# A change to a kernel

A Trainium2 kernel in raw Bass. Each change is traced through the code before it is run; then its result is given, and at the end why.

## The inputs

From the reference program:

~~~python
kernel_name = 'mk_decoder_postln_d1_seqx_r4_68b6b9'
~~~

The reference program's inputs, by name, type and shape:

~~~text
x: float32 [16, 112, 256]
ctx_1024: float32 [16, 375, 256]
L0_attn_ln0_w: float32 [256]
L0_attn_ln0_b: float32 [256]
L0_attn_ln1_w: float32 [4, 256]
L0_attn_ln1_b: float32 [4, 256]
L0_attn_ln2_w: float32 [4, 256]
L0_attn_ln2_b: float32 [4, 256]
L0_attn_time_decay: float32 [4, 256]
L0_attn_time_first: float32 [4, 256]
L0_attn_tmk: float32 [4, 256]
L0_attn_tmv: float32 [4, 256]
L0_attn_tmr: float32 [4, 256]
L0_attn_Wk: float32 [4, 256, 256]
L0_attn_Wv: float32 [4, 256, 256]
L0_attn_Wr: float32 [4, 256, 256]
L0_attn_Wo: float32 [4, 256, 256]
L0_attn_cmk: float32 [4, 256]
L0_attn_cmr: float32 [4, 256]
L0_attn_Wck: float32 [4, 1024, 256]
L0_attn_Wcv: float32 [4, 256, 1024]
L0_attn_Wcr: float32 [4, 256, 256]
L0_xattn_Wq: float32 [256, 256]
L0_xattn_bq: float32 [256]
L0_xattn_Wk: float32 [256, 256]
L0_xattn_bk: float32 [256]
L0_xattn_Wv: float32 [256, 256]
L0_xattn_bv: float32 [256]
L0_xattn_Wp: float32 [256, 256]
L0_xattn_bp: float32 [256]
L0_ffn_w_router: float32 [256, 8]
L0_ffn_w_gating: float32 [256, 8]
L0_ffn_w_gate: float32 [8, 256, 1024]
L0_ffn_w_up: float32 [8, 256, 1024]
L0_ffn_w_down: float32 [8, 1024, 256]
~~~

## The kernel

This version passes the check below. Parts that the changes do not touch are left out, as marked.

~~~python
from contextlib import ExitStack
import concourse.bass as bass
from concourse import mybir
from concourse.alu_op_type import AluOpType as ALU
FP32 = mybir.dt.float32
F32R = mybir.dt.float32r
ACT = mybir.ActivationFunctionType
AX = mybir.AxisListType
P = 128
B, T, C = 16, 112, 256
L, F = 4, 1024
CB = C // P
G = 4
GROUPS = B // G
STEPS = L * GROUPS
T1 = T + 1
EPS = 1e-5
NEVER = -1e38
MOST = 24.0
UNIT = -0.5 / C
# ... lines 21 to 25 left out
S = 375
STILES = 3
ST = S // STILES
CG = 2
H, D = 16, 16
E = 8
FB = F // P // 2
WH = 2 * CB * FB * P + FB * C
GATE_TEMP = 0.1
N = B * T
TILES = N // P
# ... lines 37 to 63 left out
def rwkv_phase(nc, g, io):
    ctx = ExitStack()
    with ctx:
        def sb(name, shape, dt=FP32):
            return ctx.enter_context(nc.sbuf_tensor(name, shape, dt))
        def sem(name):
            return ctx.enter_context(nc.semaphore(name))
        x = g["x"]
        ident = g["ident"]
# ... lines 73 to 79 left out
        eps, most = sb("eps", [P, 1]), sb("most", [P, 1])
        xn = {1: sb("xn1", [T, G, C]), 2: sb("xn2", [T, G, C])}
        st = {k: sb(f"st{k}", [T, G // 2, 6]) for k in (0, 1, 2)}
        moments = {k: st[k][:].rearrange("p i (e n) -> p (i e) n", n=3) for k in (0, 1, 2)}
        mean = {k: moments[k][:, :, 1] for k in (0, 1, 2)}
        m2 = {k: moments[k][:, :, 2] for k in (0, 1, 2)}
        lnv = {k: sb(f"lnv{k}", [T, G]) for k in (0, 1, 2)}
        y0 = {k: sb(f"y0{k}", [T, G]) for k in (0, 1, 2)}
        yy = {k: sb(f"yy{k}", [T, G]) for k in (0, 1, 2)}
        rstd = {k: sb(f"rstd{k}", [T, G]) for k in (0, 1, 2)}
        shift = sb("shift", [T, G])
# ... lines 91 to 103 left out
        lnden, rec = e2b[:, :, :, 1:T1], e1b[:, :, :, 1:T1]
# ... lines 105 to 110 left out
        pair = [ctx.enter_context(nc.psum_tensor(f"pair{i}", [P, 2, 512], FP32)) for i in range(4)]
# ... lines 112 to 114 left out
        w_in = {n: sem("w_in_" + n) for n in ("k", "v", "r", "o", "cr", "cv")}
        stage_in, whi_ready, wlo_ready = sem("stage_in"), sem("whi_ready"), sem("wlo_ready")
        const_set = sem("const_set")
        lnstat = {k: sem(f"lnstat{k}") for k in (0, 1, 2)}
        lnlog = {k: sem(f"lnlog{k}") for k in (0, 1, 2)}
        lny0 = {k: sem(f"lny0{k}") for k in (0, 1, 2)}
# ... lines 121 to 123 left out
        shift_ready = sem("shift_ready")
# ... lines 125 to 127 left out
        arg_ready, side_ready, exp_ready = sem("arg_ready"), sem("side_ready"), sem("exp_ready")
# ... lines 129 to 137 left out
        HIDDEN = (1, 0, 2, 1)
# ... lines 139 to 191 left out
            def did(ins):
                ins.then_inc(dve_step, 1)
                steps[0] += 1
                return steps[0]
            def after(n):
                dve.wait_ge(dve_step, n)
            def chunk(m):
                c = m % GROUPS
                return x[:, c * G:(c + 1) * G, :]
# ... lines 201 to 206 left out
            def rsqrt(k, m):
                dve.wait_ge(lny0[k], m + 1)
                after(did(dve.tensor_tensor(yy[k][:], y0[k][:], y0[k][:], ALU.mult)))
                after(did(dve.scalar_tensor_tensor(yy[k][:], m2[k], C * EPS, yy[k][:], ALU.add, ALU.mult)))
                after(did(dve.scalar_tensor_tensor(rstd[k][:], yy[k][:], -3.0 * C, y0[k][:], ALU.add, ALU.mult)))
            def normalise(k, out, xc, done=None):
                for i in range(G):
                    last = dve.tensor_scalar(out[:, i, :], xc[:, i, :], mean[k][:, i:i + 1], rstd[k][:, i:i + 1],
                                             ALU.subtract, ALU.mult)
                    if i < G - 1 or done is None:
                        n = did(last)
                if done is not None:
                    last.then_inc(done, 1)
                return n
# ... lines 221 to 394 left out
        def _(act):
# ... lines 396 to 416 left out
            def out(m, which, dst, done, func=ACT.Copy, scale=1.0):
                act.wait_ge(kvr_done, 3 * m + which + 1)
                act.activation(dst, pair[KVR[which]][:, :, 0:G * T].rearrange("p b (g t) -> p b g t", t=T), func,
                               scale=scale).then_inc(done, 1)
# ... lines 421 to 462 left out
            def gate(m):
# ... lines 464 to 466 left out
                act.activation(cth[:], pair[3][0:T].rearrange("p i (g c) -> p (i g) c", c=C), ACT.Tanh,
                               scale=0.5).then_inc(cth_ready, 1)
# ... lines 469 to 527 left out
        def _(pe):
            pe.wait_ge(const_set, 12)
            def turn(k, m, banks):
                pe.wait_ge(xn_ready[k], m + 1)
                for b in range(CB):
                    for i in range(G):
                        ins = pe.transpose(banks[:, b, i * T:(i + 1) * T], xn[k][:, i, b * P:(b + 1) * P],
                                           ident[0:T, 0:T])
                    ins.then_inc(turned[k], 1)
# ... lines 537 to 545 left out
            def tokens_out(banks, src, w, ready, count, waits):
                for i in range(G):
                    for b in range(CB):
                        if i == 0 and b < waits:
                            pe.wait_ge(ready, count + b + 1)
                        ins = pe.matmul(banks[0:T, i // 2, (i % 2) * C:(i % 2 + 1) * C], src[:, b, i, :], w[:, b, :],
                                        start=b == 0, stop=b == CB - 1)
                return ins
            def hidden(m, j):
                banks = pair[HIDDEN[j]]
# ... lines 556 to 584 left out
            for s in range(-3, STEPS + 1):
                m = s
                if valid(m):
                    pe.wait_ge(w_in["o"], 16 * (m // GROUPS + 1))
# ... lines 589 to 592 left out
                    tokens_out(pair[0], rw[m % 2], wo, wkv_ready, m, 1).then_inc(wo_done, 1)
                m = s - 1
                if valid(m):
                    pe.wait_ge(wlo_ready, 2 * (m // GROUPS) + 2)
                    pe.wait_ge(w_in["cv"], 16 * (m // GROUPS + 1))
# ... lines 598 to 622 left out
                if valid(m):
                    pe.wait_ge(w_in["cr"], 16 * (m // GROUPS + 1))
                    if m:
                        pe.wait_ge(cq_done, 2 * m)
                    tokens_out(pair[3], mixed["cr"], wcr, mix2_ready, 4 * m, CB).then_inc(cr_done, 1)
# ... lines 628 to 638 left out
                    pe.wait_ge(relu_done, 4 * m + 1)
                    hidden(m, 3)
def attention_phase(nc, g, io):
    ctx = ExitStack()
    with ctx:
        def sb(name, shape, dt=FP32):
            return ctx.enter_context(nc.sbuf_tensor(name, shape, dt))
# ... lines 646 to 693 stand in the diff
            i, c = n % G, n // G
            return i, (c if c < GROUPS else None), (c - 1 if c else None)
# ... lines 696 to 701 stand in the diff
                pool.memset(v[i][:, :, :, P:P + 1], 1.0).then_inc(const_set, 1)
            m = mask[:].rearrange("p (a b) -> p a b", b=D)
            pool.wait_ge(mask_set, 1)
            pool.affine_select(out=m, in_=m, compare_op=ALU.is_ge, fill=0.0, base=0, pattern=[[-D, P // D], [0, D]],
                               channel_multiplier=1).then_inc(mask_set, 1)
            pool.wait_ge(mask_set, 2)
            pool.affine_select(out=m, in_=m, compare_op=ALU.is_ge, fill=0.0, base=D - 1,
                               pattern=[[D, P // D], [0, D]], channel_multiplier=-1).then_inc(mask_set, 1)
        @block.sync
        def _(sp):
# ... lines 712 to 724 stand in the diff
            load_half(sp, g["raw"][0], io, 0, 0, g["raw_in"][0])
            for j in range(2, B // CG):
                sp.wait_ge(proj_done, CG * (j - 1))
                load_context(sp, io, ct, ct_in, j)
                if j * CG % G == 0 and j * CG // G >= 2:
                    c = j * CG // G
                    sp.wait_ge(sum_done, c - 1)
                    load_x(c)
            for c in range(GROUPS):
                sp.wait_ge(x2_ready, c + 1)
                sp.dma_start(io["x2"].rearrange("(s t) c -> t s c", t=T)[:, c * G:(c + 1) * G, :],
                             x[:, c * G:(c + 1) * G, :]).then_inc(g["x2_kept"], 16)
        @block.vector
        def _(dve):
            steps = [0]
            def did(ins):
                ins.then_inc(dve_step, 1)
                steps[0] += 1
                return steps[0]
            def after(n):
                dve.wait_ge(dve_step, n)
            def chunk(c):
# ... lines 747 to 846 stand in the diff
                dve.wait_ge(g["x2t_ready"], c + 1)
                after(did(dve.tensor_copy(g["xh"][:, :, cols], g["x2t"][:, :, cols])))
                dve.tensor_tensor(g["xl"][:, :, cols], g["x2t"][:, :, cols], g["xh"][:, :, cols], ALU.subtract)\
                    .then_inc(g["xl_ready"], 1)
            def low_weights(j):
# ... lines 852 to 867 stand in the diff
                    add_input(c1)
                if i == 2 and c1 is not None:
                    q_normalise(c1)
                if i == 3 and c2 is not None:
                    add_attention(c2)
# ... lines 873 to 914 stand in the diff
                    .then_inc(g["x2t_ready"], 1)
            def high_weights(j):
                if j == 0:
# ... lines 918 to 929 stand in the diff
                if i == 0 and c1 is not None:
                    rsqrt0(1, c1)
                if i == 3 and c2 is not None:
                    rsqrt0(2, c2)
                if i == 3 and c1 is not None:
                    act.wait_ge(q_turned, CB * (c1 + 1))
                    act.activation(qt[c1 % 2][:], qbanks[:, :, 0:G * T], ACT.Copy).then_inc(qt_ready, 1)
                if n + 1 < B:
# ... lines 938 to 949 stand in the diff
            act.wait_ge(g["r_done"], 1)
# ... lines 951 to 1025 stand in the diff
                        pe.wait_ge(g["x2t_ready"], c)
# ... lines 1027 to 1036 stand in the diff
    with ctx:
        def sb(name, shape, dt=FP32):
            return ctx.enter_context(nc.sbuf_tensor(name, shape, dt))
        def sem(name):
            return ctx.enter_context(nc.semaphore(name))
        x, ident, raw, raw_in, x2_kept = g["x"], g["ident"], g["raw"], g["raw_in"], g["x2_kept"]
        eps = sb("eps4", [P, 1])
        xh, xl, xt, logit, acc = g["xh"], g["xl"], g["x2t"], g["logit"], g["acc"]
# ... lines 1045 to 1053 stand in the diff
        st, mv = sb("fst", [P, TILES, 6]), sb("fmv", [P, TILES, 2])
        lnv, y0, yy, rstd, shift = (sb(n, [P, TILES]) for n in ("flnv", "fy0", "fyy", "frstd", "fshift"))
        turned = ctx.enter_context(nc.psum_tensor("fbanks01", [P, 2, 512], FP32))
        bank = [turned[:, 0], turned[:, 1]]
        bank += [ctx.enter_context(nc.psum_tensor(f"fbank{i}", [P, 512], FP32)) for i in range(2, 8)]
        eps_set, xk_in = sem("feps_set"), sem("xk_in")
        x_turned, xt_ready, xl_ready, logit_ready = g["x2_turned"], g["x2t_ready"], g["xl_ready"], g["logit_ready"]
        larg_ready, lexp_ready, cw_ready = sem("larg_ready"), sem("lexp_ready"), sem("cw_ready")
# ... lines 1062 to 1065 left out
        lnstat, lnlog, lny0, shift_ready, out_ready, out_stored = (sem(n) for n in (
# ... lines 1067 to 1075 left out
        def tiles(c):
            return range(c * COLS // P, min((c + 1) * COLS, N) // P)
# ... lines 1078 to 1093 left out
        def _(pool):
            pool.memset(eps[:], EPS).then_inc(eps_set, 1)
        @block.sync
        def _(sp):
            load_half(sp, raw[1], io, 0, 1, raw_in[1])
            with sp.Fori(1, E) as e:
                for h in range(2):
                    sp.wait_ge(wh_ready, SPLIT_E * e - SPLIT_E + 3 * h + 3)
                    sp.wait_ge(wl_ready, SPLIT_E * e - SPLIT_E + 3 * h + 3)
                    load_half(sp, raw[h], io, e, h, raw_in[h])
            sp.wait_ge(x2_kept, 16 * GROUPS)
            sp.dma_start(xk[:], io["x2"].rearrange("(k p) c -> p k c", p=P)).then_inc(xk_in, 16)
            for c in range(GROUPS):
                k = slice(tiles(c).start, tiles(c).stop)
                sp.wait_ge(out_ready, c + 1)
                sp.dma_start(io["out"].rearrange("b t c -> (b t) c").rearrange("(k p) c -> p k c", p=P)[:, k, :],
                             acc[:, k, :]).then_inc(out_stored, 16)
            sp.wait_ge(out_stored, 16 * GROUPS)
        @block.vector
        def _(dve):
            steps = [0]
            def did(ins):
                ins.then_inc(dve_step, 1)
                steps[0] += 1
                return steps[0]
            def after(n):
                dve.wait_ge(dve_step, n)
            def split_x(c):
                cols = slice(c * G * T, (c + 1) * G * T)
                dve.wait_ge(xt_ready, c + 1)
                after(did(dve.tensor_copy(xh[:, :, cols], xt[:, :, cols])))
                dve.tensor_tensor(xl[:, :, cols], xt[:, :, cols], xh[:, :, cols], ALU.subtract).then_inc(xl_ready, 1)
            def low_weights(e, h, j):
                reached(dve, wh_ready, e * SPLIT_E + 3 * h + j + 1)
                reached(dve, down_done, e * DOWN_E + downs(h * GROUPS - GROUPS))
                dve.tensor_tensor(part(wl[h], j), part(raw[h], j), part(wh[h], j), ALU.subtract).then_inc(wl_ready, 1)
            def combine_weights():
                lf = logit[:].rearrange("p w k e -> p (w k) e")
                ct = cw[:].rearrange("p e k -> p k e")
# ... lines 1133 to 1162 left out
            def accumulate(e, t, start):
                for i, k in enumerate(tiles(t % GROUPS)):
                    if i % 2 == 0:
                        dve.wait_ge(down_done, e * DOWN_E + downs(t) + i // 2 + 1)
                    ps = bank[4 + 2 * (t % 2) + i // 2][:, (i % 2) * C:(i % 2 + 1) * C]
# ... lines 1168 to 1190 left out
            def final_stats(c):
                k = tiles(c)
                xc = xk[:, k.start:k.stop, :]
# ... lines 1194 to 1196 left out
                for i in k:
                    last = did(dve.bn_stats(st[:, i, :], xk[:, i, :]))
                after(last)
                for i in k:
                    last = dve.bn_aggr(mv[:, i, :], st[:, i, :])
# ... lines 1202 to 1227 left out
        def _(act):
# ... lines 1229 to 1265 left out
            def rsqrt0(c):
# ... lines 1267 to 1269 left out
                act.wait_ge(lnlog, c + 1)
                act.activation(y0[:, k], lnv[:, k], ACT.Exp, scale=-0.5).then_inc(lny0, 1)
            def final_norm(c):
                act.wait_ge(shift_ready, c + 1)
                for k in tiles(c):
                    ins = act.activation(acc[:, k, :], xk[:, k, :], ACT.Identity, bias=shift[:, k:k + 1],
                                         scale=rstd[:, k:k + 1])
# ... lines 1277 to 1333 left out
def build(nc, io):
    with ExitStack() as ctx:
        g = {
            "x": ctx.enter_context(nc.sbuf_tensor("x", [T, B, C], FP32)),
            "ident": ctx.enter_context(nc.sbuf_tensor("ident", [P, P], FP32)),
            "raw": [ctx.enter_context(nc.sbuf_tensor(f"raw{i}", [P, WH], FP32)) for i in range(2)],
            "ct_in": [ctx.enter_context(nc.semaphore(f"ct_in{i}")) for i in range(2)],
            "wkv_in": ctx.enter_context(nc.semaphore("wkv_in")),
            "raw_in": [ctx.enter_context(nc.semaphore(f"raw_in{i}")) for i in range(2)],
            "x2_kept": ctx.enter_context(nc.semaphore("x2_kept")),
        }
        for n in ("x2_turned", "x2t_ready", "xl_ready", "wh_ready", "wl_ready", "wrt_in", "r_done", "logit_ready"):
            g[n] = ctx.enter_context(nc.semaphore(n))
        g["stage"] = g["raw"][0][:, 0:CB * F]
        cols = CB * CG * S
# ... lines 1349 to 1351 left out
        g["xh"], g["xl"] = (ctx.enter_context(nc.sbuf_tensor(n, [P, CB, N], F32R)) for n in ("xh", "xl"))
        g["wh"], g["wl"] = ([ctx.enter_context(nc.sbuf_tensor(n, [P, WH], F32R))] for n in ("wh0", "wl0"))
        g["acc"] = ctx.enter_context(nc.sbuf_tensor("acc", [P, TILES, C], FP32))
        g["x2t"] = g["acc"][:].rearrange("p k c -> p (k c)").rearrange("p (b n) -> p b n", b=CB)
        g["wrt"] = ctx.enter_context(nc.sbuf_tensor("wrt", [P, CB, 2 * E], FP32))
        g["logit"] = ctx.enter_context(nc.sbuf_tensor("logit", [P, 2, TILES, E], FP32))
        attention_phase(nc, g, io)
        expert_phase(nc, g, io)
def lay_out(inputs):
    import numpy as np
    def rows(w):
        *lead, k, n = w.shape
        return np.ascontiguousarray(np.moveaxis(w.reshape(*lead, k // P, P, n), -3, -2))
    a = {k.removeprefix("L0_"): np.asarray(v) for k, v in inputs.items()}
    out = {"x": a["x"], "ln0_w": a["attn_ln0_w"], "ln0_b": a["attn_ln0_b"]}
    for n, name in (("k", "Wk"), ("v", "Wv"), ("r", "Wr"), ("o", "Wo"), ("ck", "Wck"), ("cr", "Wcr"), ("cv", "Wcv")):
        out["w_" + n] = rows(np.swapaxes(a["attn_" + name], -1, -2))
    prm = [a["attn_" + n] for n in ("ln1_w", "ln1_b", "tmk", "tmv", "tmr", "time_decay", "time_first", "ln2_w",
                                    "ln2_b", "cmk", "cmr")]
    out["prm"] = np.ascontiguousarray(np.stack(prm).reshape(len(prm), L, CB, P).transpose(3, 1, 2, 0))
# ... lines 1372 to 1379 stand in the diff
    return out
def kernel(**inputs):
    import concourse.bacc as bacc
    from concourse.bass_utils import run_bass_kernel_spmd
    nc = bacc.Bacc("TRN2", target_bir_lowering=False, num_devices=1)
    arrays = lay_out(inputs)
    io = {n: nc.dram_tensor(f"in_{n}", a.shape, mybir.dt.from_np(a.dtype), kind="ExternalInput").ap()
          for n, a in arrays.items()}
    io["x2"] = nc.dram_tensor("x2_kept", (N, C), FP32, kind="Internal").ap()
    io["out"] = nc.dram_tensor("out_x", (B, T, C), FP32, kind="ExternalOutput").ap()
    build(nc, io)
    r = run_bass_kernel_spmd(nc, [{f"in_{n}": a for n, a in arrays.items()}], core_ids=[0])
    return r.results[0]["out_x"]
~~~

## The check

Each version is built for the chip and then run in the instruction-level simulator with its race detector on. The run must end, and the outputs must be finite and agree with the reference within bounds. A version can fail by a data race, a semaphore race, a deadlock, NaN or inf, wrong values, a read of memory that it has not written, or a refusal by the build. The simulator fills memory that was never written with NaN and refuses most reads of bytes that still belong to an earlier tile.

## Change 1, to the kernel above

~~~diff
--- before.py
+++ after.py
@@ -646,48 +646,55 @@
         def sem(name):
             return ctx.enter_context(nc.semaphore(name))
         x, ident = g["x"], g["ident"]
-        wkv, bk, bv = g["wkv"], sb("bk", [ST, C]), sb("bv", [P, C])
-        mask = sb("mask", [P, P])
-        bvm = sb("bvm", [P, CB, P])
+        wkv, mask = g["wkv"], sb("mask", [P, P])
+        ones, onesr = sb("ones", [2, P]), sb("onesr", [2, P], F32R)
+        rows, rowm = sb("rows", [2, 3, C]), sb("rowm", [2, 3, C])
+        rowh, rowl, bias = (sb(n, [2, 3, C], F32R) for n in ("rowh", "rowl", "bias"))
+        bv = sb("bv", [P, CB, 2])
         ct = g["ct"] + [sb("ct1", [P, CB, CG * S])[:]]
         k = [sb(f"k{i}", [ST, STILES, C]) for i in range(2)]
         v = [sb(f"v{i}", [ST, STILES, CB, P + 1]) for i in range(2)]
         top, total, rec = (sb(n, [ST, STILES * H]) for n in ("top", "total", "rec"))
-        kc = sb("kc", [P, CB])
-        kvm = sb("kvm", [P, CB, P])
-        kvbd, kcbd = (sb(n, [P, 2 * G, CB, P]) for n in ("kvbd", "kcbd"))
+        kvbd = sb("kvbd", [P, 2 * G, CB, P])
+        kcm = sb("kcm", [P, 2 * G, CB, P // D])
         wq, wp = sb("wq", [P, CB, C]), sb("wp", [P, CB, C])
-        bq, bp = sb("bq", [T, C]), sb("bp", [T, C])
         eps = sb("eps3", [P, 1])
         xin = [sb(f"xin{i}", [T, G, C]) for i in range(2)]
-        st, mv = ({i: sb(f"{n}{i}", [T, G, w]) for i in (1, 2)} for n, w in (("ast", 6), ("amv", 2)))
-        lnv, y0, yy, rstd = ({i: sb(f"{n}{i}", [T, G]) for i in (1, 2)} for n in ("alnv", "ay0", "ayy", "arstd"))
+        st = {i: sb(f"ast{i}", [T, G // 2, 6]) for i in (1, 2)}
+        moments = {i: st[i][:].rearrange("p i (e n) -> p (i e) n", n=3) for i in (1, 2)}
+        mean = {i: moments[i][:, :, 1] for i in (1, 2)}
+        m2 = {i: moments[i][:, :, 2] for i in (1, 2)}
+        lnv, y0, yy, rstd, shift = ({i: sb(f"{n}{i}", [T, G]) for i in (1, 2)}
+                                    for n in ("alnv", "ay0", "ayy", "arstd", "ashift"))
         xt = sb("xt", [P, CB, G * T])
-        q = sb("q", [T, G, C])
-        qtop, qtotal, qrec = (sb(n, [T, G * H]) for n in ("qtop", "qtotal", "qrec"))
+        q = [sb(f"q{i}", [T, G, C]) for i in range(2)]
+        qtop, qtotal, qrec, drec = (sb(n, [T, G * H]) for n in ("qtop", "qtotal", "qrec", "drec"))
         qt = [sb(f"qt{i}", [P, CB, G * T]) for i in range(2)]
-        den, lnden, rden = (sb(n, [P, CB, G * T]) for n in ("den", "alnden", "rden"))
+        num = sb("num", [T, G, C])
         ot = sb("ot", [P, CB, G * T])
-        pj = sb("pj", [T, G, C])
-        proj = ctx.enter_context(nc.psum_tensor("proj", [P, STILES, 512], FP32))
+        proj = ctx.enter_context(nc.psum_tensor("proj", [P, 2 * STILES, C], FP32))
         kvp = ctx.enter_context(nc.psum_tensor("kvp", [P, 512], FP32))
         qbanks = ctx.enter_context(nc.psum_tensor("qbanks", [P, 2, 512], FP32))
         abanks = ctx.enter_context(nc.psum_tensor("abanks", [P, 2, 512], FP32))
-        wkv_in, b_in, ct_in = g["wkv_in"], sem("b_in"), g["ct_in"]
-        const_set, mask_set, bvm_ready = sem("aconst_set"), sem("mask_set"), sem("bvm_ready")
-        proj_done, kv_done = sem("proj_done"), sem("kv_done")
-        v_ready, arg_ready, exp_ready, k_ready = sem("v_ready"), sem("karg_ready"), sem("kexp_ready"), sem("k_ready")
-        kbias_done, kc_ready, bd_ready = sem("kbias_done"), sem("kc_ready"), sem("bd_ready")
-        w_in = sem("aw_in")
+        DEN = 2 * (P + 2)
+        dens = kvp[0:T, DEN:DEN + G * H]
+        wkv_in, ct_in = g["wkv_in"], g["ct_in"]
+        rows_in, bv_in, w_in = sem("rows_in"), sem("bv_in"), sem("aw_in")
+        const_set, mask_set = sem("aconst_set"), sem("mask_set")
+        bias_ready, pbias_done = sem("bias_ready"), sem("pbias_done")
+        v01_done, v2_done, proj_done, kv_done = sem("v01_done"), sem("v2_done"), sem("proj_done"), sem("kv_done")
+        v01_ready, v2_ready, den_read = sem("v01_ready"), sem("v2_ready"), sem("den_read")
+        arg_ready, exp_ready, k_ready = sem("karg_ready"), sem("kexp_ready"), sem("k_ready")
+        bd_ready = sem("bd_ready")
         xin_in = [sem(f"xin_in{i}") for i in range(2)]
         sum_done = sem("sum_done")
-        lnstat, lnlog, lny0 = ({i: sem(f"{n}{i}") for i in (1, 2)} for n in ("alnstat", "alnlog", "alny0"))
+        lnstat, lnlog, lny0, shift_ready = ({i: sem(f"{n}{i}") for i in (1, 2)}
+                                            for n in ("alnstat", "alnlog", "alny0", "ashift_ready"))
         x1_ready, x1_turned, xt_ready = sem("x1_ready"), sem("x1_turned"), sem("xt_ready")
-        q_done, qbias_done, qarg_ready, qexp_ready, q_ready = (sem(n) for n in (
-            "q_done", "qbias_done", "qarg_ready", "qexp_ready", "q_ready"))
-        q_turned, qt_ready, den_done, num_done = sem("q_turned"), sem("qt_ready"), sem("aden_done"), sem("num_done")
-        den_read, rden_ready, ot_ready = sem("den_read"), sem("rden_ready"), sem("ot_ready")
-        pj_done, pj_read, x2_ready = sem("pj_done"), sem("pj_read"), sem("x2_ready")
+        q_done, qarg_ready, qexp_ready, q_ready = (sem(n) for n in ("q_done", "qarg_ready", "qexp_ready", "q_ready"))
+        q_turned, qt_ready, num_done, o_ready = sem("q_turned"), sem("qt_ready"), sem("num_done"), sem("o_ready")
+        o_turned, ot_ready = sem("o_turned"), sem("ot_ready")
+        pj_done, x2_added, x2_ready = sem("pj_done"), sem("x2_added"), sem("x2_ready")
         dve_step = sem("adve_step")
         SLOTS = B + G
         def stage(n):
@@ -696,6 +703,7 @@
         block = ctx.enter_context(nc.Block())
         @block.gpsimd
         def _(pool):
+            pool.memset(ones[:], 1.0).then_inc(const_set, 1)
             pool.memset(eps[:], EPS).then_inc(const_set, 1)
             pool.memset(mask[:], 1.0).then_inc(mask_set, 1)
             for i in range(2):
@@ -712,13 +720,12 @@
             xv = io["x"].rearrange("b t c -> t b c")
             def load_x(c):
                 sp.dma_start(xin[c % 2][:], xv[:, c * G:(c + 1) * G, :]).then_inc(xin_in[c % 2], 16)
-            sp.dma_start(bk[:], io["bk"].partition_broadcast(ST)).then_inc(b_in, 16)
-            sp.dma_start(bv[:], io["bv"].partition_broadcast(P)).then_inc(b_in, 16)
+            for j, name in enumerate(("bk", "bq", "bp")):
+                sp.dma_start(rows[:, j, :], io[name].partition_broadcast(2)).then_inc(rows_in, 16)
+            sp.dma_start(bv[:], io["bv"]).then_inc(bv_in, 16)
             load_x(0)
             for tile, name in ((wq, "wq"), (wp, "wp")):
                 sp.dma_start(tile[:], io[name]).then_inc(w_in, 16)
-            for tile, name in ((bq, "bq"), (bp, "bp")):
-                sp.dma_start(tile[:], io[name].partition_broadcast(T)).then_inc(w_in, 16)
             load_x(1)
             load_context(sp, io, ct, ct_in, 1)
             sp.dma_start(g["wrt"][:], io["wrt"]).then_inc(g["wrt_in"], 16)
@@ -747,100 +754,94 @@
                 return x[:, c * G:(c + 1) * G, :]
             def tiles(banks):
                 return banks[0:T].rearrange("p i (g c) -> p (i g) c", c=C)
-            def over_tokens(t):
-                return t[:].unsqueeze(1).broadcast_to([T, G, C])
             def heads(t):
-                return t[:].rearrange("p t (h d) -> p (t h) d", d=D)
+                return t.rearrange("p t (h d) -> p (t h) d", d=D)
+            def head_banks(banks):
+                return banks[0:T].rearrange("p i (h d) -> p (i h) d", d=D)
             def spread(t):
                 return t[:].unsqueeze(2).broadcast_to([t.shape[0], t.shape[1], D])
+            def split_rows(j, n):
+                r = slice(j, j + n)
+                after(did(dve.tensor_copy(rowh[:, r], rows[:, r])))
+                n1 = did(dve.tensor_tensor(rowl[:, r], rows[:, r], rowh[:, r], ALU.subtract))
+                n2 = did(dve.tensor_scalar(rowm[:, r], rowh[:, r], ident[0:2, 0:1], None, ALU.mult))
+                after(max(n1, n2))
+                dve.scalar_tensor_tensor(bias[:, r], rowl[:, r], ident[0:2, 1:2], rowm[:, r], ALU.mult, ALU.add)\
+                    .then_inc(bias_ready, 1)
+            def output_bias():
+                dve.wait_ge(pbias_done, 1)
+                after(did(dve.tensor_tensor(rows[:, 2, :], kvp[0:2, 0:C], rows[:, 2, :], ALU.add)))
+                split_rows(2, 1)
             def block_diagonals(s):
                 ps = kvp[:, 0:CB * (P + 1)].rearrange("p (b n) -> p b n", b=CB)
                 o = s % (2 * G)
-                dve.wait_ge(kc_ready, s + 1)
-                if s:
-                    dve.wait_ge(bd_ready, 2 * s)
+                dve.wait_ge(kv_done, s + 1)
                 if s >= 2 * G:
                     dve.wait_ge(num_done, s // G - 1)
-                n = did(dve.tensor_tensor(kvm[:], ps[:, :, 0:P], mask[:].unsqueeze(1).broadcast_to([P, CB, P]), ALU.mult))
-                for b in range(CB):
-                    did(dve.tensor_scalar(kcbd[:, o, b, :], mask[:], kc[:, b:b + 1], None, ALU.mult))
-                after(n)
-                for b in range(CB):
-                    dve.scalar_tensor_tensor(kvbd[:, o, b, :], bvm[:, b, :], kc[:, b:b + 1], kvm[:, b, :],
-                                             ALU.mult, ALU.add).then_inc(bd_ready, 1)
+                dve.tensor_tensor(kvbd[:, o], ps[:, :, 0:P], mask[:].unsqueeze(1).broadcast_to([P, CB, P]), ALU.mult)\
+                    .then_inc(bd_ready, 1)
+                dve.tensor_tensor(kcm[:, o], ps[:, :, P:P + 1].broadcast_to([P, CB, P // D]),
+                                  mask[:, 0:P:D].unsqueeze(1).broadcast_to([P, CB, P // D]), ALU.mult)\
+                    .then_inc(bd_ready, 1)
             def k_arguments(s):
-                ks = k[s % 2]
-                dve.wait_ge(v_ready, s + 1)
+                ks = k[s % 2][:]
+                ps = heads(proj[0:ST, 0:STILES, :])
+                dve.wait_ge(proj_done, s + 1)
+                dve.wait_ge(v2_ready, s + 1)
+                after(did(dve.tensor_reduce(top[:], ps, AX.X, ALU.max)))
                 if s >= 2:
                     dve.wait_ge(kv_done, s - 1)
-                if s:
-                    dve.wait_ge(k_ready, s)
-                dve.tensor_tensor(ks[:], proj[0:ST, :, 0:C], bk[:].unsqueeze(1).broadcast_to([ST, STILES, C]),
-                                  ALU.add).then_inc(kbias_done, 1)
-                dve.wait_ge(kbias_done, s + 1)
-                after(did(dve.tensor_reduce(top[:], heads(ks), AX.X, ALU.max)))
-                dve.tensor_tensor(heads(ks), heads(ks), spread(top), ALU.subtract).then_inc(arg_ready, 1)
+                dve.tensor_tensor(heads(ks), ps, spread(top), ALU.subtract).then_inc(arg_ready, 1)
             def k_normalise(s):
-                ks = k[s % 2]
+                ks = k[s % 2][:]
                 dve.wait_ge(exp_ready, s + 1)
                 after(did(dve.tensor_reduce(total[:], heads(ks), AX.X, ALU.add)))
                 after(did(dve.reciprocal(rec[:], total[:])))
                 dve.tensor_tensor(heads(ks), heads(ks), spread(rec), ALU.mult).then_inc(k_ready, 1)
             def stats(i, c):
                 xc = chunk(c)
-                for j in range(G):
-                    n = did(dve.bn_stats(st[i][:, j, :], xc[:, j, :]))
-                after(n)
-                for j in range(G):
-                    last = dve.bn_aggr(mv[i][:, j, :], st[i][:, j, :])
-                    if j < G - 1:
-                        did(last)
-                last.then_inc(lnstat[i], 1)
-            def normalise(i, c, done):
-                xc = chunk(c)
+                for j in range(G // 2):
+                    dve.bn_stats(st[i][:, j, :], xc[:, 2 * j:2 * j + 2, :].rearrange("p g c -> p c g"))\
+                        .then_inc(lnstat[i], 1)
+            def rsqrt(i, c):
                 dve.wait_ge(lny0[i], c + 1)
                 after(did(dve.tensor_tensor(yy[i][:], y0[i][:], y0[i][:], ALU.mult)))
-                after(did(dve.scalar_tensor_tensor(yy[i][:], mv[i][:, :, 1], EPS, yy[i][:], ALU.add, ALU.mult)))
-                after(did(dve.tensor_scalar(yy[i][:], yy[i][:], -0.5, 1.5, ALU.mult, ALU.add)))
+                after(did(dve.scalar_tensor_tensor(yy[i][:], m2[i], C * EPS, yy[i][:], ALU.add, ALU.mult)))
+                after(did(dve.tensor_scalar(yy[i][:], yy[i][:], UNIT, 1.5, ALU.mult, ALU.add)))
                 after(did(dve.tensor_tensor(rstd[i][:], yy[i][:], y0[i][:], ALU.mult)))
-                for j in range(G):
-                    last = dve.tensor_scalar(xc[:, j, :], xc[:, j, :], mv[i][:, j, 0:1], rstd[i][:, j:j + 1],
-                                             ALU.subtract, ALU.mult)
-                    if j < G - 1:
-                        did(last)
-                last.then_inc(done, 1)
+                dve.scalar_tensor_tensor(shift[i][:], mean[i], -1.0, rstd[i][:], ALU.mult, ALU.mult)\
+                    .then_inc(shift_ready[i], 1)
             def add_input(c):
                 dve.wait_ge(xin_in[c % 2], 16 * (c // 2 + 1))
                 dve.tensor_tensor(chunk(c), chunk(c), xin[c % 2][:], ALU.add).then_inc(sum_done, 1)
                 dve.wait_ge(sum_done, c + 1)
                 stats(1, c)
             def q_arguments(c):
-                if c:
-                    dve.wait_ge(q_turned, CB * c)
+                qc = q[c % 2][:]
                 dve.wait_ge(q_done, c + 1)
-                dve.tensor_tensor(q[:], tiles(qbanks), over_tokens(bq), ALU.add).then_inc(qbias_done, 1)
-                dve.wait_ge(qbias_done, c + 1)
-                after(did(dve.tensor_reduce(qtop[:], heads(q), AX.X, ALU.max)))
-                dve.tensor_tensor(heads(q), heads(q), spread(qtop), ALU.subtract).then_inc(qarg_ready, 1)
+                after(did(dve.tensor_reduce(qtop[:], head_banks(qbanks), AX.X, ALU.max)))
+                if c >= 2:
+                    dve.wait_ge(o_turned, CB * (c - 1))
+                dve.tensor_tensor(heads(qc), head_banks(qbanks), spread(qtop), ALU.subtract).then_inc(qarg_ready, 1)
             def q_normalise(c):
+                qc = q[c % 2][:]
                 dve.wait_ge(qexp_ready, c + 1)
-                after(did(dve.tensor_reduce(qtotal[:], heads(q), AX.X, ALU.add)))
+                after(did(dve.tensor_reduce(qtotal[:], heads(qc), AX.X, ALU.add)))
                 after(did(dve.reciprocal(qrec[:], qtotal[:])))
-                dve.tensor_tensor(heads(q), heads(q), spread(qrec), ALU.mult).then_inc(q_ready, 1)
+                dve.tensor_tensor(heads(qc), heads(qc), spread(qrec), ALU.mult).then_inc(q_ready, 1)
+            def denominators(c):
+                dve.wait_ge(num_done, c + 1)
+                dve.reciprocal(drec[:], dens).then_inc(den_read, 1)
             def attend(c):
-                dve.wait_ge(rden_ready, c + 1)
-                after(did(dve.tensor_tensor(den[:], den[:], rden[:], ALU.mult)))
-                after(did(dve.scalar_tensor_tensor(den[:], den[:], 2.0, rden[:], ALU.subtract, ALU.mult)))
-                dve.wait_ge(num_done, c + 1)
-                after(did(dve.tensor_tensor(den[:], den[:], abanks[:, :, 0:G * T], ALU.mult)))
-                if c:
-                    dve.wait_ge(pj_done, c)
-                dve.tensor_tensor(ot[:], qt[c % 2][:], den[:], ALU.subtract).then_inc(ot_ready, 1)
+                qc = q[c % 2][:]
+                dve.wait_ge(den_read, c + 1)
+                after(did(dve.tensor_tensor(heads(num[:]), head_banks(abanks), spread(drec), ALU.mult)))
+                dve.wait_ge(q_turned, CB * (c + 1))
+                dve.tensor_tensor(qc, qc, num[:], ALU.add).then_inc(o_ready, 1)
             def add_attention(c):
                 dve.wait_ge(pj_done, c + 1)
-                dve.tensor_tensor(pj[:], tiles(abanks), over_tokens(bp), ALU.add).then_inc(pj_read, 1)
-                dve.wait_ge(pj_read, c + 1)
-                after(did(dve.tensor_tensor(chunk(c), chunk(c), pj[:], ALU.add)))
+                dve.tensor_tensor(chunk(c), chunk(c), tiles(abanks), ALU.add).then_inc(x2_added, 1)
+                dve.wait_ge(x2_added, c + 1)
                 stats(2, c)
             def split_x2(c):
                 cols = slice(c * G * T, (c + 1) * G * T)
@@ -852,16 +853,17 @@
                 dve.wait_ge(g["wh_ready"], j + 1)
                 dve.tensor_tensor(part(g["wl"][0], j), part(g["raw"][0], j), part(g["wh"][0], j), ALU.subtract)\
                     .then_inc(g["wl_ready"], 1)
+            dve.wait_ge(const_set, 4)
+            after(did(dve.tensor_copy(onesr[:], ones[:])))
+            dve.wait_ge(rows_in, 48)
+            split_rows(0, 2)
             dve.wait_ge(mask_set, 3)
-            dve.wait_ge(b_in, 32)
-            dve.tensor_tensor(bvm[:], bv[:].rearrange("p (b c) -> p b c", b=CB),
-                              mask[:].unsqueeze(1).broadcast_to([P, CB, P]), ALU.mult).then_inc(bvm_ready, 1)
-            dve.wait_ge(bvm_ready, 1)
-            dve.wait_ge(w_in, 64)
             for n in range(SLOTS):
                 i, c1, c2 = stage(n)
                 if n < B:
                     k_arguments(n)
+                if n == 0:
+                    output_bias()
                 if 0 < n <= B:
                     block_diagonals(n - 1)
                 if i == 0 and c1 is not None:
@@ -873,42 +875,39 @@
                 if n < B:
                     k_normalise(n)
                 if i == 0 and c1 is not None:
-                    normalise(1, c1, x1_ready)
+                    rsqrt(1, c1)
+                if i == 0 and c2 is not None:
+                    denominators(c2)
                 if i == 1 and c2 is not None:
                     attend(c2)
                 if i == 1 and c1 is not None:
                     q_arguments(c1)
                 if i == 3 and c2 is not None:
-                    normalise(2, c2, x2_ready)
+                    rsqrt(2, c2)
                 if B < n < B + GROUPS:
                     split_x2(n - B - 1)
                     low_weights(n - B - 1)
         @block.scalar
         def _(act):
             def v_out(s):
-                act.wait_ge(proj_done, s + 1)
                 if s >= 2:
                     act.wait_ge(kv_done, s - 1)
-                act.activation(v[s % 2][:, :, :, 0:P], proj[0:ST, :, C:2 * C].rearrange("p t (b c) -> p t b c", b=CB),
-                               ACT.Copy).then_inc(v_ready, 1)
-            def sums_out(s):
-                act.wait_ge(kv_done, s + 1)
-                if s:
-                    act.wait_ge(bd_ready, 2 * s)
-                act.activation(kc[:], kvp[:, P:2 * P + 2:P + 1], ACT.Copy).then_inc(kc_ready, 1)
+                for tiles, first, done, ready in ((slice(0, 2), STILES + 1, v01_done, v01_ready),
+                                                  (slice(2, 3), STILES, v2_done, v2_ready)):
+                    act.wait_ge(done, s + 1)
+                    act.activation(v[s % 2][:, tiles, :, 0:P], proj[0:ST, first:first + tiles.stop - tiles.start, :]
+                                   .rearrange("p t (b c) -> p t b c", b=CB), ACT.Copy).then_inc(ready, 1)
             def rsqrt0(i, c):
-                act.wait_ge(lnstat[i], c + 1)
-                act.activation(lnv[i][:], mv[i][:, :, 1], ACT.Ln, bias=eps[0:T, :]).then_inc(lnlog[i], 1)
+                act.wait_ge(lnstat[i], G // 2 * (c + 1))
+                act.activation(lnv[i][:], m2[i], ACT.Ln, bias=eps[0:T, :], scale=1.0 / C).then_inc(lnlog[i], 1)
                 act.wait_ge(lnlog[i], c + 1)
                 act.activation(y0[i][:], lnv[i][:], ACT.Exp, scale=-0.5).then_inc(lny0[i], 1)
-            def denominator_out(c):
-                act.wait_ge(den_done, c + 1)
-                if c:
-                    act.wait_ge(ot_ready, c)
-                act.activation(lnden[:], abanks[:, :, 0:G * T], ACT.Ln).then_inc(den_read, 1)
-                act.activation(den[:], abanks[:, :, 0:G * T], ACT.Copy).then_inc(den_read, 1)
-                act.wait_ge(den_read, 2 * c + 1)
-                act.activation(rden[:], lnden[:], ACT.Exp, scale=-1.0).then_inc(rden_ready, 1)
+            def normalise(i, c, done):
+                act.wait_ge(shift_ready[i], c + 1)
+                for j in range(c * G, (c + 1) * G):
+                    ins = act.activation(x[:, j, :], x[:, j, :], ACT.Identity, bias=shift[i][:, j % G:j % G + 1],
+                                         scale=rstd[i][:, j % G:j % G + 1])
+                ins.then_inc(done, 1)
             def x2_out(c):
                 act.wait_ge(g["x2_turned"], CB * (c + 1))
                 act.activation(g["x2t"][:, :, c * G * T:(c + 1) * G * T], qbanks[:, :, 0:G * T], ACT.Copy)\
@@ -918,12 +917,10 @@
                     act.wait_ge(g["raw_in"][0], 48)
                 act.activation(part(g["wh"][0], j), part(g["raw"][0], j), ACT.Copy).then_inc(g["wh_ready"], 1)
             act.preload_act_table_set(LN_EXP)
-            act.wait_ge(const_set, 3)
+            act.wait_ge(const_set, 4)
             v_out(0)
             for n in range(SLOTS):
                 i, c1, c2 = stage(n)
-                if 0 < n <= B:
-                    sums_out(n - 1)
                 if n < B:
                     act.wait_ge(arg_ready, n + 1)
                     act.activation(k[n % 2][:], k[n % 2][:], ACT.Exp).then_inc(exp_ready, 1)
@@ -938,12 +935,16 @@
                     v_out(n + 1)
                 if i == 1 and c1 is not None:
                     act.wait_ge(qarg_ready, c1 + 1)
-                    act.activation(q[:], q[:], ACT.Exp).then_inc(qexp_ready, 1)
-                if i == 0 and c2 is not None:
-                    denominator_out(c2)
+                    act.activation(q[c1 % 2][:], q[c1 % 2][:], ACT.Exp).then_inc(qexp_ready, 1)
+                if i == 1 and c2 is not None:
+                    act.wait_ge(o_turned, CB * (c2 + 1))
+                    act.activation(ot[:], abanks[:, :, 0:G * T], ACT.Copy).then_inc(ot_ready, 1)
                 if i == 0 and c1 is not None:
+                    normalise(1, c1, x1_ready)
                     act.wait_ge(x1_turned, CB * (c1 + 1))
                     act.activation(xt[:], qbanks[:, :, 0:G * T], ACT.Copy).then_inc(xt_ready, 1)
+                if i == 3 and c2 is not None:
+                    normalise(2, c2, x2_ready)
                 if B <= n < B + GROUPS - 1:
                     x2_out(n - B)
                     high_weights(n - B)
@@ -951,75 +952,105 @@
             logits_out(act, kvp, g, EARLY)
         @block.tensor
         def _(pe):
+            def add_bias(out, j, tokens):
+                return pe.matmul(out, onesr[:, 0:tokens], bias[:, j, :], start=False, stop=True)
             def project(s):
                 if s % CG == 0:
                     j = s // CG
                     pe.wait_ge(ct_in[j % 2], 16 * (j // 2 + 1))
+                c0 = (s % CG) * S
+                def tile(out, t, cols):
+                    for b in range(CB):
+                        ins = pe.matmul(proj[0:ST, out, :], ct[(s // CG) % 2][:, b, c0 + t * ST:c0 + (t + 1) * ST],
+                                        wkv[:, b, cols], start=b == 0, stop=b == CB - 1 and cols.start > 0)
+                    return ins if cols.start else add_bias(proj[0:ST, out, :], 0, ST)
                 if s:
-                    pe.wait_ge(kbias_done, s)
-                    pe.wait_ge(v_ready, s)
-                c0 = (s % CG) * S
-                for t in range(STILES):
-                    for b in range(CB):
-                        ins = pe.matmul(proj[0:ST, t, :], ct[(s // CG) % 2][:, b, c0 + t * ST:c0 + (t + 1) * ST],
-                                        wkv[:, b, :], start=b == 0, stop=b == CB - 1)
+                    pe.wait_ge(v01_ready, s)
+                for t in range(2):
+                    ins = tile(STILES + 1 + t, t, slice(C, 2 * C))
+                ins.then_inc(v01_done, 1)
+                if s:
+                    pe.wait_ge(v2_ready, s)
+                    pe.wait_ge(arg_ready, s)
+                tile(STILES, 2, slice(C, 2 * C))
+                if s == 0:
+                    pe.wait_ge(bias_ready, 1)
+                tile(2, 2, slice(0, C)).then_inc(v2_done, 1)
+                for t in range(2):
+                    ins = tile(t, t, slice(0, C))
                 ins.then_inc(proj_done, 1)
-            def turn(src, done):
+            def turn(banks, src, done):
                 for b in range(CB):
                     for i in range(G):
-                        ins = pe.transpose(qbanks[:, b, i * T:(i + 1) * T], src[:, i, b * P:(b + 1) * P], ident[0:T, 0:T])
+                        ins = pe.transpose(banks[:, b, i * T:(i + 1) * T], src[:, i, b * P:(b + 1) * P], ident[0:T, 0:T])
                     ins.then_inc(done, 1)
-            def tokens_out(banks, src, w, done):
+            def tokens_out(banks, src, w, j, done):
                 for i in range(G):
+                    out = banks[0:T, i // 2, (i % 2) * C:(i % 2 + 1) * C]
                     for b in range(CB):
-                        ins = pe.matmul(banks[0:T, i // 2, (i % 2) * C:(i % 2 + 1) * C], src[:, b, i * T:(i + 1) * T],
-                                        w[:, b, :], start=b == 0, stop=b == CB - 1)
+                        pe.matmul(out, src[:, b, i * T:(i + 1) * T], w[:, b, :], start=b == 0, stop=False)
+                    ins = add_bias(out, j, T)
                 ins.then_inc(done, 1)
-            def by_heads(mat, c, done):
-                for b in range(CB):
-                    for i in range(G):
-                        ins = pe.matmul(abanks[:, b, i * T:(i + 1) * T], mat[:, (c * G + i) % (2 * G), b, :],
-                                        qt[c % 2][:, b, i * T:(i + 1) * T], start=True, stop=True)
-                ins.then_inc(done, 1)
+            def by_heads(c):
+                for i in range(G):
+                    o = (c * G + i) % (2 * G)
+                    for b in range(CB):
+                        qb = qt[c % 2][:, b, i * T:(i + 1) * T]
+                        pe.matmul(abanks[0:T, i // 2, (i % 2) * C + b * P:(i % 2) * C + (b + 1) * P], qb,
+                                  kvbd[:, o, b, :], start=True, stop=True)
+                        ins = pe.matmul(dens[:, i * H + b * (H // CB):i * H + (b + 1) * (H // CB)], qb,
+                                        kcm[:, o, b, :], start=True, stop=True)
+                ins.then_inc(num_done, 1)
             pe.wait_ge(wkv_in, 16)
+            pe.wait_ge(const_set, 4)
             project(0)
-            pe.wait_ge(w_in, 64)
+            pe.wait_ge(w_in, 32)
+            pe.wait_ge(bv_in, 16)
+            for b in range(CB):
+                ins = pe.matmul(kvp[0:2, 0:C], bv[:, b, :], wp[:, b, :], start=b == 0, stop=b == CB - 1)
+            ins.then_inc(pbias_done, 1)
             for n in range(SLOTS):
                 i, c1, c2 = stage(n)
                 if i == 1 and c1 is not None:
                     pe.wait_ge(xt_ready, c1 + 1)
-                    tokens_out(qbanks, xt, wq, q_done)
-                if i == 1 and c2 is not None:
-                    pe.wait_ge(den_read, 2 * (c2 + 1))
-                    by_heads(kvbd, c2, num_done)
+                    tokens_out(qbanks, xt, wq, 1, q_done)
                 if i == 2 and c2 is not None:
                     pe.wait_ge(ot_ready, c2 + 1)
-                    tokens_out(abanks, ot, wp, pj_done)
+                    pe.wait_ge(bias_ready, 2)
+                    tokens_out(abanks, ot, wp, 2, pj_done)
                 if i == 3 and c1 is not None:
                     pe.wait_ge(q_ready, c1 + 1)
-                    turn(q, q_turned)
+                    turn(qbanks, q[c1 % 2], q_turned)
                 if n + 1 < B:
                     project(n + 1)
                 if i == 0 and c2 is not None:
                     pe.wait_ge(bd_ready, 2 * n)
                     pe.wait_ge(qt_ready, c2 + 1)
                     if c2:
-                        pe.wait_ge(pj_read, c2)
-                    by_heads(kcbd, c2, den_done)
+                        pe.wait_ge(x2_added, c2)
+                    by_heads(c2)
                 if n < B:
                     pe.wait_ge(k_ready, n + 1)
+                    pe.wait_ge(v01_ready, n + 1)
+                    if i == 0 and c2 is not None:
+                        pe.wait_ge(den_read, c2 + 1)
                     if n:
                         pe.wait_ge(bd_ready, 2 * n)
+                    else:
+                        pe.wait_ge(bias_ready, 2)
                     for b in range(CB):
                         for t in range(STILES):
                             ins = pe.matmul(kvp[:, b * (P + 1):(b + 1) * (P + 1)], k[n % 2][:, t, b * P:(b + 1) * P],
                                             v[n % 2][:, t, b, :], start=t == 0, stop=t == STILES - 1)
                     ins.then_inc(kv_done, 1)
+                if i == 1 and c2 is not None:
+                    pe.wait_ge(o_ready, c2 + 1)
+                    turn(abanks, q[c2 % 2], o_turned)
                 if i == 0 and c1 is not None:
                     pe.wait_ge(x1_ready, c1 + 1)
                     if c1:
                         pe.wait_ge(qt_ready, c1)
-                    turn(x[:, c1 * G:(c1 + 1) * G, :], x1_turned)
+                    turn(qbanks, x[:, c1 * G:(c1 + 1) * G, :], x1_turned)
                 if B <= n < B + GROUPS - 1:
                     c = n - B
                     if c:
@@ -1027,10 +1058,10 @@
                     else:
                         pe.wait_ge(qt_ready, GROUPS)
                     pe.wait_ge(x2_ready, c + 1)
-                    turn(x[:, c * G:(c + 1) * G, :], g["x2_turned"])
+                    turn(qbanks, x[:, c * G:(c + 1) * G, :], g["x2_turned"])
             pe.wait_ge(g["wrt_in"], 16)
             pe.wait_ge(g["x2t_ready"], GROUPS - 1)
-            pe.wait_ge(bd_ready, 2 * B)
+            pe.wait_ge(den_read, GROUPS)
             route(pe, kvp, g, EARLY)
 def expert_phase(nc, g, io):
     ctx = ExitStack()
@@ -1045,9 +1076,11 @@
         top, total, rec = (sb(n, [P, 2 * TILES]) for n in ("ltop", "ltotal", "lrec"))
         cw = sb("cw", [P, E, TILES])
         cws, cwr = sb("cws", [P, TILES]), sb("cwr", [P, TILES])
+        sb("gap_w", [P, 8])
         wh, wl = g["wh"] + [sb("wh1", [P, WH], F32R)], g["wl"] + [sb("wl1", [P, WH], F32R)]
         sil = [sb(f"sil{i}", [P, COLS]) for i in range(2)]
         hf = [sb(f"hf{i}", [P, COLS]) for i in range(2)]
+        sb("gap_h", [P, 56])
         hh = [sb(f"hh{i}", [P, FB, COLS], F32R) for i in range(2)]
         hl = [sb(f"hl{i}", [P, FB, COLS], F32R) for i in range(2)]
         xk = sb("xk", [P, TILES, C])
@@ -1372,8 +1405,9 @@
     out["ctx_t"] = np.ascontiguousarray(a["ctx_1024"].reshape(B * S, CB, P).transpose(2, 1, 0))
     out["wkv"] = np.concatenate([rows(a["xattn_Wk"].T), rows(a["xattn_Wv"].T)], axis=-1)
     out["wq"], out["wp"] = rows(a["xattn_Wq"].T), rows(a["xattn_Wp"].T)
-    for n in "kvqp":
+    for n in "kqp":
         out["b" + n] = a["xattn_b" + n]
+    out["bv"] = np.ascontiguousarray(np.repeat(a["xattn_bv"].reshape(CB, P).T[:, :, None], 2, axis=2))
     out["wrt"] = np.concatenate([rows(a["ffn_w_router"]), rows(a["ffn_w_gating"])], axis=-1)
     for n in ("w_gate", "w_up", "w_down"):
         out[n] = a["ffn_" + n]
~~~

### Trace

1. Hunks in order.
- Declarations: `bk`, `bq`, `bp`, `bvm`, `kvm`, `kcbd`, `den`, `pj` go; `rows`, `bias`, `onesr`, `kcm`, two `q`, `num`, `drec` come. `proj` becomes [P,6,256].
- Pool: one more `const_set` increment.
- SP: three `rows` loads, one `bv` load, `w_in` now from two loads.
- DVE: biases split into rows, K arguments straight from PSUM, LN without `bn_aggr`, a new `denominators`, a new `attend`.
- ACT: V copied out in two parts; normalise moves here; `ot` comes from `abanks`.
- PE: bias through a 2-row matmul, reordered `project`, `by_heads` by tokens, and a transpose of o.
- Expert phase: `gap_w` and `gap_h`, unused. Host: `bv` becomes [128,2,2].

2. PSUM space. `proj` is 6·256·4 = 6144 B, three banks; `kvp` 1, `qbanks` 2, `abanks` 2. That makes 8 of 8. Indices 0,1 (K0,K1) are the first bank, 2,3 (K2,V2) the second, 4,5 (V0,V1) the third. SBUF: about 29 KB leaves the attention phase (`kcbd` 8192, `den` trio 10752, `pj` 4096, others) and about 25 KB comes, so it shrinks. The gaps add 256 B per partition to the expert phase.

3. Do two engines meet in the second `proj` bank? `project(s)` waits `v2_ready >= s` and `arg_ready >= s` before V2, and issues `tile(2, 2, ...)` before `v2_done`. ACT reads V2 only after that, while PE writes K0 and K1 in the first bank. DVE waits `proj_done` and `v2_ready >= s+1`, so it comes after ACT's read. The third bank has `v01_ready >= s`. At s=0 no reader exists; at s=15 the same waits hold with 15. No overlap.

4. Accumulation bits. The Trainium skill's PSUM page says a start matmul clears bits over the whole bank for the written quadrants. Could a start kill an open group? Each tile runs b=0, b=1, then, for K, `add_bias` with `start=False`, before the next group opens in that bank. `tokens_out` does the same per token group. In `by_heads`, every matmul is its own group; `dens` is in the `kvp` bank, where kv(n-1) has ended and kv(n) has not begun. Sound.

5. Bias values. `rowm = rowh * ident[:,0]` keeps row 0, `rowl * ident[:,1]` keeps row 1, so `bias` is high part over low part, and ones sum them. Both matmul operands are F32R, and partitions 0:2 match. Every RAW on DVE in the bias code has an `after`. `rows_in` reaches 48 from three loads. `onesr` is complete before `bias_ready` reaches 1, which PE awaits before its first use.

6. Algebra of `bv`. The weighted V average gives q·KV/(q·kc) + bv, and it then meets `wp`, hence bv·Wp + bp. The host lays `bv` as [p,b] twice; the matmul gives kvp[0:2,0:256] with the same row on both partitions. `output_bias` adds it to `rows[:, 2]`, matching `j=2`. The old `ot = qt - (-num/den)` equals the new q + num/den.

7. Is `kvp` overwritten before that read? kv(0) waits `bias_ready >= 2`, set after `output_bias`. Does this lock? DVE slot 0: `k_arguments(0)`, then `pbias_done`, which PE gives before its loop. PE's `project(1)` needs `arg_ready >= 1`, already issued on DVE. It moves.

8. `dens`: columns 260 to 323, beyond kv's 258. At slot 4 PE waits `bd_ready >= 8`; `block_diagonals(3)` makes 2·4 = 8, so both DVE reads of `kvp` have ended. `by_heads(0)` writes, `num_done` = 1, DVE reads it in `denominators(0)`, and kv(4) waits `den_read >= 1`. Before `denominators`, DVE runs `k_normalise(4)` and `rsqrt(1,1)`; these need `exp_ready` and `lny0`, from ACT instructions that do not need kv(4). At slot 16 there is no kv; `route` waits `den_read >= 4`. Closed at both ends.

9. Head order: `dens` index i·16 + b·8 + h; `head_banks` gives i·32 halves over two banks, that is (token group)·16 + head. `mask[:, 0:P:D]` has 8 columns, 1 where partition p lies in head h. Shapes of `num` and `q` are [T,64,16] under `heads`, and that of `drec` under `spread`. They agree.

10. `kvbd`/`kcm` reuse: s=8 writes slot 0 after `num_done >= 1`; s=12 writes slot 4 after `num_done >= 2`. `num_done` is incremented by the last matmul of `by_heads`, covering both matrices.

11. `abanks` through slots 4 to 8: `by_heads(0)`; DVE reads in `attend`, finished by its `after` before `o_ready`; PE transposes; ACT reads after `o_turned >= 2`; PE `tokens_out` after `ot_ready`; DVE reads after `pj_done`; slot 8 waits `x2_added >= 1`. Each hand-over has a wait.

12. Could slot 5 deadlock? ACT: `v_out(6)` needs `kv_done >= 5` (slot 4) and project(6); then `qarg_ready >= 2`, then `o_turned >= 2`. DVE: `k_normalise(5)`, `attend(0)`, `q_arguments(1)`; the last needs `q_done >= 2`, first on PE in that slot. PE kv(5) needs `v01_ready >= 6`, from slot 4, and then `o_ready`. No cycle.

13. `q` buffers. `attend` waits `q_turned >= 2(c+1)` before overwriting q; `q_arguments(2)` waits `o_turned >= 2`, the turn of c=0. `qt[c%2]` is rewritten after a q turn that follows `by_heads(c-2)` on PE. `qbanks` is read twice by DVE before `qarg_ready`, and PE's next write waits `q_ready`.

14. LN: two `bn_stats` per chunk, interleaved pairs, so even and odd elements belong to separate tokens; count 256, m2 = 256·var. ACT takes scale 1/C; DVE uses C·EPS and -0.5/C. `lnstat` waits 2(c+1), from two increments. Is `shift` overwritten while ACT reads it? `rsqrt(i,c+1)` waits `lny0`, which ACT gives after `normalise(i,c)` in its strict FIFO. In-place x: `shift_ready` follows the stats reads; DVE's later add comes after `pj_done`, which lies behind `ot_ready` from ACT, behind its normalise.

15. Remaining counts: `const_set` is ones, eps, v0, v1 = 4. V's third tile before kv: `k_ready` lies behind DVE's `v2_ready` wait. `proj_done` rises on the last PE instruction of a step, so `ct` reloads are safe. `w_in` 32 matches two loads. The tail, slot 17: `o_turned >= 8`, then `x2_out(1)`; `split_x2(0)` follows `attend(3)`; `x2t_ready` 1 came in slot 16. It drains.

16. Legality: one PSUM input per DVE instruction, fp32 PSUM writes only by PE, all SBUF pairs start at partition 0. An F32R matmul with 125 stationary columns inside an fp32 group is the one unusual form; the Trainium skill does not give a rule against it. `ident` is filled in the omitted first phase, whose transposes use it.

17. Weighing: no access stands unordered and no count disagrees. The riskiest new access is `dens` sharing the `kvp` bank, closed by `pe.wait_ge(den_read, c2 + 1)` and `pe.wait_ge(bd_ready, 2 * n)`. The remaining doubt is a builder rule on the mixed-dtype group. The forecast is a pass.

Verdict before the run: it passes the check (chance of passing: 85 in 100).

### Result

The version passed the check. It also gave the right result on a Trainium2 chip.

## Why change 1 passed

A near version failed with a data race:

~~~text
PsumBankConflict: PSUM bank conflict (core 0): Activation READ(proj) and the earlier DVE READ(proj) both use PSUM bank 0, partitions 0-31, and nothing orders them: the earlier instruction is DVE instruction #869 and engine Activation is only synchronized with DVE instructions through #868.
Prior Instruction I-5723 : DVE TensorReduce wait:S[proj_done]>=1 out=[dt.float32@top_set:[[48, 125], [1, 48]]] in=[dt.float32@proj_set:[[1536, 125], [512, 3], [16, 16], [1, 16]]] op=AluOpType.max axis=AxisListType.X  update:S[adve_step]++1
[cut]
~~~

From that version to this one (the hunks that bear on the fault; 4 others are left out):

~~~diff
--- before.py
+++ after.py
@@ -673,5 +673,5 @@
         num = sb("num", [T, G, C])
         ot = sb("ot", [P, CB, G * T])
-        proj = ctx.enter_context(nc.psum_tensor("proj", [P, STILES, 512], FP32))
+        proj = ctx.enter_context(nc.psum_tensor("proj", [P, 2 * STILES, C], FP32))
         kvp = ctx.enter_context(nc.psum_tensor("kvp", [P, 512], FP32))
         qbanks = ctx.enter_context(nc.psum_tensor("qbanks", [P, 2, 512], FP32))
@@ -683,6 +683,7 @@
         const_set, mask_set = sem("aconst_set"), sem("mask_set")
         bias_ready, pbias_done = sem("bias_ready"), sem("pbias_done")
-        proj_done, kv_done = sem("proj_done"), sem("kv_done")
-        v_ready, arg_ready, exp_ready, k_ready = sem("v_ready"), sem("karg_ready"), sem("kexp_ready"), sem("k_ready")
+        v01_done, v2_done, proj_done, kv_done = sem("v01_done"), sem("v2_done"), sem("proj_done"), sem("kv_done")
+        v01_ready, v2_ready, den_read = sem("v01_ready"), sem("v2_ready"), sem("den_read")
+        arg_ready, exp_ready, k_ready = sem("karg_ready"), sem("kexp_ready"), sem("k_ready")
         bd_ready = sem("bd_ready")
         xin_in = [sem(f"xin_in{i}") for i in range(2)]
@@ -785,13 +786,11 @@
             def k_arguments(s):
                 ks = k[s % 2][:]
-                ps = proj[0:ST, :, 0:C]
+                ps = heads(proj[0:ST, 0:STILES, :])
                 dve.wait_ge(proj_done, s + 1)
-                after(did(dve.tensor_reduce(top[:].rearrange("p (t h) -> p t h", h=H),
-                                            ps.rearrange("p t (h d) -> p t h d", d=D), AX.X, ALU.max)))
+                dve.wait_ge(v2_ready, s + 1)
+                after(did(dve.tensor_reduce(top[:], ps, AX.X, ALU.max)))
                 if s >= 2:
                     dve.wait_ge(kv_done, s - 1)
-                dve.tensor_tensor(ks.rearrange("p t (h d) -> p t h d", d=D), ps.rearrange("p t (h d) -> p t h d", d=D),
-                                  top[:].rearrange("p (t h) -> p t h", h=H).unsqueeze(3)
-                                  .broadcast_to([ST, STILES, H, D]), ALU.subtract).then_inc(arg_ready, 1)
+                dve.tensor_tensor(heads(ks), ps, spread(top), ALU.subtract).then_inc(arg_ready, 1)
             def k_normalise(s):
                 ks = k[s % 2][:]
@@ -888,9 +891,11 @@
         def _(act):
             def v_out(s):
-                act.wait_ge(proj_done, s + 1)
                 if s >= 2:
                     act.wait_ge(kv_done, s - 1)
-                act.activation(v[s % 2][:, :, :, 0:P], proj[0:ST, :, C:2 * C].rearrange("p t (b c) -> p t b c", b=CB),
-                               ACT.Copy).then_inc(v_ready, 1)
+                for tiles, first, done, ready in ((slice(0, 2), STILES + 1, v01_done, v01_ready),
+                                                  (slice(2, 3), STILES, v2_done, v2_ready)):
+                    act.wait_ge(done, s + 1)
+                    act.activation(v[s % 2][:, tiles, :, 0:P], proj[0:ST, first:first + tiles.stop - tiles.start, :]
+                                   .rearrange("p t (b c) -> p t b c", b=CB), ACT.Copy).then_inc(ready, 1)
             def rsqrt0(i, c):
                 act.wait_ge(lnstat[i], G // 2 * (c + 1))
@@ -954,16 +959,24 @@
                     j = s // CG
                     pe.wait_ge(ct_in[j % 2], 16 * (j // 2 + 1))
+                c0 = (s % CG) * S
+                def tile(out, t, cols):
+                    for b in range(CB):
+                        ins = pe.matmul(proj[0:ST, out, :], ct[(s // CG) % 2][:, b, c0 + t * ST:c0 + (t + 1) * ST],
+                                        wkv[:, b, cols], start=b == 0, stop=b == CB - 1 and cols.start > 0)
+                    return ins if cols.start else add_bias(proj[0:ST, out, :], 0, ST)
                 if s:
+                    pe.wait_ge(v01_ready, s)
+                for t in range(2):
+                    ins = tile(STILES + 1 + t, t, slice(C, 2 * C))
+                ins.then_inc(v01_done, 1)
+                if s:
+                    pe.wait_ge(v2_ready, s)
                     pe.wait_ge(arg_ready, s)
-                    pe.wait_ge(v_ready, s)
-                c0 = (s % CG) * S
-                for t in range(STILES):
-                    for b in range(CB):
-                        pe.matmul(proj[0:ST, t, :], ct[(s // CG) % 2][:, b, c0 + t * ST:c0 + (t + 1) * ST],
-                                  wkv[:, b, :], start=b == 0, stop=False)
+                tile(STILES, 2, slice(C, 2 * C))
                 if s == 0:
                     pe.wait_ge(bias_ready, 1)
-                for t in range(STILES):
-                    ins = add_bias(proj[0:ST, t, 0:C], 0, ST)
+                tile(2, 2, slice(0, C)).then_inc(v2_done, 1)
+                for t in range(2):
+                    ins = tile(t, t, slice(0, C))
                 ins.then_inc(proj_done, 1)
             def turn(banks, src, done):
~~~

The easiest place to break was the three `proj` banks, which PE writes and both ACT and DVE read. The Trainium skill's PSUM page makes two engines on one bank and quadrant a collision, reads against reads included.

With rows of 256 fp32, K0 and K1 fill the first bank, K2 and V2 the second, V0 and V1 the third. Only the second has two readers. DVE's reduce over K0 to K2 stands behind `dve.wait_ge(v2_ready, s + 1)`, so ACT has finished V2. The next V2 write stands behind `pe.wait_ge(v2_ready, s)` and `pe.wait_ge(arg_ready, s)`. ACT then reads V2 only after `v2_done`, while PE writes the first bank.

The near version kept K and V of each tile in one 512-wide row, one bank. ACT's `v_out` and DVE's `tensor_reduce` both waited for `proj_done` (from s=2 on, `v_out` also for an older `kv_done`), and neither waited for the other. The message shows this: the reduce, DVE #869, waits `S[proj_done]>=1` and steps `[512, 3]`, and Activation is synchronized with DVE only through #868. The Activation instruction is not printed; it is likely the `v_out(0)` copy. The collision rule comes from the message and the skill page, the missing order from the code. What the near version does on a chip was not run; the page measured such read pairs as errors with wrong data.

The trace in hindsight. The forecast was right. Steps 2 and 3 decided it: they place V2 and K2 in one bank and close the two readers with `v2_ready`, the wait whose absence the near run exposes. Step 17 ranked the `dens` sharing of the `kvp` bank as riskiest; that access is closed by the lines it quotes, but the near message concerns `proj`. The recount agrees: columns 260 to 323, `bd_ready` 8 at slot 4, `o_turned` 8 at slot 17, 256 B of gaps. Step 16's doubt over F32R bias matmuls in an fp32 group is settled by the build, the simulator run and the right result on the chip. Its remark on who fills `ident` rested on left-out lines, and step 14's interleaved `bn_stats` layout on no quoted page.

To carry over. When a change lets one engine read PSUM directly while another copies from the same tensor, map each region to its 2 KiB bank and require a wait between the two readers of any shared bank and quadrant; a common wait on the producer does not order them.
